# A change to a kernel

A Trainium2 kernel in raw Bass. Each change is traced through the code before it is run; then its result is given, and at the end why.

## The inputs

From the reference program:

~~~python
kernel_name = 'mk_adaln_d1_jaxref_r8_4649f5'
~~~

The reference program's inputs, by name, type and shape:

~~~text
L0_attn_x: float32 [4, 512, 256]
L0_attn_attn_norm_w: float32 [256]
L0_attn_ffn_norm_w: float32 [256]
L0_attn_w_qkv: float32 [768, 256]
L0_attn_w_o: float32 [256, 256]
L0_attn_w_up: float32 [1024, 256]
L0_attn_w_down: float32 [256, 512]
L0_ffn_Wg: float32 [704, 256]
L0_ffn_Wu: float32 [704, 256]
L0_ffn_Wd: float32 [256, 704]
L0_ffn_Wr: float32 [8, 256]
L0_ffn_Ag: float32 [8, 16, 256]
L0_ffn_Bg: float32 [8, 704, 16]
L0_ffn_Au: float32 [8, 16, 256]
L0_ffn_Bu: float32 [8, 704, 16]
L0_ffn_Ad: float32 [8, 16, 704]
L0_ffn_Bd: float32 [8, 256, 16]
L0_c: float32 [4, 256]
L0_wmod: float32 [256, 1536]
~~~

## The kernel

This version passes the check below. Parts that the changes do not touch are left out, as marked.

~~~python
from contextlib import ExitStack
import numpy as np
import concourse.bass as bass
from concourse import mybir
ALU = mybir.AluOpType
ACT = mybir.ActivationFunctionType
F32 = mybir.dt.float32
F32R = mybir.dt.float32r
BF16 = mybir.dt.bfloat16
AX_X = mybir.AxisListType.X
P = 128
B, S, D = 4, 512, 256
KT = D // P
HEADS, HD = 32, 8
BLOCK = S // 4
INTER = 512
# ... lines 17 to 23 left out
GH = 4
HALF = HEADS // 2
GQ = HALF // GH
BLOCKS = S // BLOCK
UNITS = 2 * BLOCKS
AHEAD = 2
PARTS = 3
MROW = PARTS * 32
KS = MROW + GH
# ... lines 33 to 35 left out
TAIL = DFF - FULL
# ... lines 37 to 43 left out
    places, at = {}, 0
# ... lines 45 to 57 left out
    for kt in range(KT):
# ... lines 59 to 72 left out
    pieces, at = [], 0
    for _, src, run in KEPT_RUNS:
# ... lines 75 to 92 left out
    def __init__(self, sem, per_row, before=0):
        self.sem, self.per_row, self.before = sem, per_row, before
    def count(self, row, k, ahead=0):
        return row * self.per_row + (self.before + k + ahead * self.per_row)
# ... lines 97 to 102 left out
def adaln_kernel(nc, x, smalls, wmod, wsplit, wplain, consts, masks, out):
    with ExitStack() as ctx:
        def sb(name, shape, dt=F32):
            return ctx.enter_context(nc.sbuf_tensor(name, shape, dt))
        def signal(name, per_row, before=0):
            return Signal(ctx.enter_context(nc.semaphore(name)), per_row, before)
        w_hi = sb("w_hi", [P, TAIL + SPLIT_COLS], F32R)
        w_lo = sb("w_lo", [P, TAIL + SPLIT_COLS], F32R)
        w_plain = sb("w_plain", [P, PLAIN_COLS])
        const = sb("const", [P, CONST_COLS])
        mask = sb("mask", [P, 3, P], BF16)
# ... lines 114 to 121 stand in the diff
        n_hi = sb("n_hi", [P, KT, S], F32R)
        n_lo = sb("n_lo", [P, KT, S], F32R)
        q_st = sb("q_st", [P, HEADS // GH, S], F32R)
        with nc.sbuf_tensor("k_f", [P, HEADS // GH, S], F32) as k_f:
# ... lines 126 to 132 left out
        arena = sb("arena", [P, 10, S])
        with nc.sbuf_tensor("tile_f", [P, 16, S], F32) as tile_f:
# ... lines 135 to 146 left out
        bank = ctx.enter_context(nc.psum_tensor("bank", [P, 8, S], F32))
        def hi_lo(name):
            at = KEPT[name]
            width = SPLIT[name][1] if name in SPLIT else KT * P
            return w_hi[:, at:at + width], w_lo[:, at:at + width]
        def plain(name):
            at, width = PLAIN[name]
            return w_plain[:, at:at + width]
        def con(name):
            at, width = CONST[name]
            return const[:, at:at + width]
        xc = arena[:, 0:2, :]
        sq = arena[:, 2:4, :]
        v_sb = arena[:, 4:6, :].rearrange("p a (b f) -> p (a b) f", b=2)
        ctx_n = arena[:, 6:8, :]
# ... lines 162 to 165 left out
        silu_out = [arena[:, 2 + i, :] for i in range(2)]
# ... lines 167 to 171 left out
        x_res = tile_f[:, 12:14, :]
# ... lines 173 to 176 left out
        q_ex = [arena_r[:, 4 * i:4 * i + 4, :].rearrange("p g (h s) -> p g h s", h=GH) for i in range(2)]
# ... lines 178 to 195 left out
        tail_stacked = signal("tail_stacked", 0)
        cond_ready = signal("cond_ready", 0)
# ... lines 198 to 204 stand in the diff
                ("std_ready", 2), ("rstd_ready", 2), ("rstd_spread", 2), ("scaled", KT), ("shifted", 1),
# ... lines 206 to 212 stand in the diff
        qk_copied = signal("qk_copied", 4)
        swapped = signal("swapped", 4)
# ... lines 215 to 218 left out
        rope_lo = signal("rope_lo", 4)
# ... lines 220 to 229 left out
        max_done = signal("max_done", 2 * UNITS)
        max_t = signal("max_t", UNITS)
        max_rows = signal("max_rows", UNITS)
        s2_ready = signal("s2_ready", 2 * UNITS)
        exp_done = signal("exp_done", 2 * UNITS)
# ... lines 235 to 241 stand in the diff
        gate_ready = signal("gate_ready", MT)
        up_silu = signal("up_silu", MT)
# ... lines 244 to 266 left out
        ff_prod = signal("ff_prod", FT * VARIANTS)
        ff_hi = signal("ff_hi", FT * VARIANTS)
# ... lines 269 to 275 stand in the diff
        fills = [("s1", 0), ("s1", 1), ("t", 0), ("s1", 2), ("s1", 3), ("t", 1)]
        slot_of = dict(zip(fills, (0, 1, 0, 1, 0, 1)))
        for u in range(UNITS):
            for a in range(2):
                fills += [("s2", 2 * u + a)] + ([("s1", 2 * (u + AHEAD) + a)] if u + AHEAD < UNITS else [])
# ... lines 281 to 285 left out
        def slot(fill):
            at = (2, 4, 0)[slot_of[fill]]
# ... lines 288 to 293 stand in the diff
            tile, step = P // 4, GH * P // 4 + HD
            flat = v_ex[:].rearrange("p j c -> p (j c)")
            whole = flat[:, 0:(GQ - 1) * step + (GH - 1) * tile + HD]
            return bass.AP(whole.tensor, whole.offset, [whole.ap[0], [step, GQ], [tile, GH], [1, HD]])
# ... lines 298 to 302 left out
        def tile_stacked(engine, row, i, ahead):
            engine.wait_ge(stacked[i].sem, stacked[i].count(row, PARTS * GQ * 16, ahead))
        def half_stacked(engine, row, half, ahead):
            for i in (2 * half, 2 * half + 1):
                if i == 3 and row + ahead == 0:
                    engine.wait_ge(first_stacked.sem, PARTS * GQ * 16)
                else:
                    engine.wait_ge(stacked[i].sem, stacked[i].count(row, PARTS * GQ * 16, ahead))
        def stack_parts(engine, i, parts, done=None):
            half, is_k = i // 2, i % 2
            hi, lo = rope_hl[i]
            dest = k_st if is_k else q_st
            for part in parts:
                src = lo if part == (1 if is_k else 2) else hi
                for gq in range(GQ):
                    engine.dma_start(dest[32 * part:32 * part + 32, half * GQ + gq, :].bitcast(F32),
                                     src[32 * gq:32 * gq + 32, :].bitcast(F32))\
                        .then_inc((done or stacked[i]).sem, 16)
        def stack_tile(engine, row, i, ahead):
# ... lines 322 to 326 left out
            engine.wait_ge(rope_lo.sem, rope_lo.count(row, i + 1, ahead))
# ... lines 328 to 336 left out
        def _(sp):
# ... lines 338 to 369 left out
            def highs_back(i):
                half, is_k = i // 2, i % 2
                dest, stack_of = (k_high, k_st) if is_k else (q_high, q_st)
                for gq in range(GQ):
                    src = stack_of[0:32, half * GQ + gq, :]
# ... lines 375 to 411 left out
        def _(pool):
# ... lines 413 to 424 left out
            def spread_keys(row, u, ahead):
                blk, half = u % BLOCKS, u // BLOCKS
                if u in (0, BLOCKS):
                    tile = high_back[2 * half + 1]
                    pool.wait_ge(tile.sem, tile.count(row, GQ * 16, ahead))
                if u >= 2:
                    pool.wait_ge(s1_ready.sem, s1_ready.count(row, 2 * (u - 1), ahead))
                elif ahead:
                    pool.wait_ge(s1_ready.sem, s1_ready.count(row, 2 * UNITS))
                else:
                    pool.wait_ge(high_back[1].sem, GQ * 16)
# ... lines 436 to 439 left out
            def spread_queries(row, u, ahead):
                blk, half = u % BLOCKS, u // BLOCKS
                if u in (0, BLOCKS):
                    tile = stacked[2 * half]
                    pool.wait_ge(tile.sem, tile.count(row, PARTS * GQ * 16, ahead))
                if u >= 2:
# ... lines 446 to 454 stand in the diff
            def spread_values(row, u, ahead):
                blk, half = u % BLOCKS, u // BLOCKS
# ... lines 457 to 460 left out
                elif ahead:
                    pool.wait_ge(pv_done.sem, pv_done.count(row, 2 * UNITS))
                values = v_sb[:, blk, half * P:(half + 1) * P].rearrange("p (g j d) -> p g j d", g=GQ, d=HD)
                nc.gpsimd.tensor_tensor(value_places(), values,
                                        con("one").unsqueeze(2).unsqueeze(3).broadcast_to([P, GQ, GH, HD]),
                                        ALU.mult).then_inc(v_spread.sem, 1)
# ... lines 467 to 473 left out
            def row_steps(row, last):
# ... lines 475 to 483 left out
                if not last:
# ... lines 485 to 489 left out
                    pool.wait_ge(rope_lo.sem, rope_lo.count(row, 4, 1))
# ... lines 491 to 511 left out
            spread_values(0, 0, 0)
            pool.wait_ge(rope_done.sem, 4)
# ... lines 514 to 519 stand in the diff
        @block.scalar
        def _(act):
            act.wait_ge(small_loaded.sem, 16)
            nc.scalar.activation(act_c[:], small[:, 2 * KT:], ACT.Silu).then_inc(cond_ready.sem, 1)
            nc.scalar.preload_act_table(ACT.Sqrt)
# ... lines 525 to 528 left out
            def high_parts(i):
                half, is_k = i // 2, i % 2
                nc.scalar.copy((k_high if is_k else q_high)[:, half, :], rope_hl[i][0].bitcast(F32))\
                    .then_inc(high_back[i].sem, GQ * 16)
            def squares(norm, n, src):
                for t in range(KT):
                    last = nc.scalar.activation(sq[:, t, :], src[:, t, :], ACT.Square)
                last.then_inc(norm.sq_ready.sem, 1)
            def deviation(norm, row, n, ahead):
# ... lines 538 to 554 stand in the diff
                if i >= 2:
                    act.wait_ge(swapped.sem, swapped.count(row, i - 1, ahead))
# ... lines 557 to 564 left out
            def rms_highs(norm, row, ahead):
                for t in range(KT):
                    act.wait_ge(norm.rms_normed.sem, norm.rms_normed.count(row, t + 1, ahead))
                    nc.scalar.copy(n_hi[:, t, :], xc[:, t, :]).then_inc(norm.n_hi_ready.sem, 1)
            def second_norm_highs(row):
# ... lines 570 to 581 stand in the diff
                copy_qk(row, 0, 1)
                nc.scalar.preload_act_table(ACT.Sqrt)
                act.wait_ge(rest.centred.sem, rest.centred.count(row, 1))
                squares(rest, 1, xc)
# ... lines 586 to 598 left out
            def max_to_rows(row, u, ahead):
                blk, half = u % BLOCKS, u // BLOCKS
                act.wait_ge(max_t.sem, max_t.count(row, u + 1, ahead))
                src = slot(("t", u))[MROW:KS, 0, :].rearrange("p (g s) -> p g s", s=P)
# ... lines 603 to 611 left out
            def row_steps(row, last):
                for u in range(UNITS):
                    for a in range(2):
# ... lines 615 to 624 left out
                        else:
                            nc.scalar.activation(prob[a], scores, ACT.Exp, scale=SCALE).then_inc(exp_done.sem, 1)
                        if row == n == 0:
                            max_to_rows(0, 1, 0)
                    if u == 0:
                        act.wait_ge(out_ready.sem, out_ready.count(row, 0))
                        act.wait_ge(front.shifted.sem, front.shifted.count(row, 1))
                        nc.scalar.copy(h[:], h_next[:]).then_inc(h_moved.sem, 1)
# ... lines 633 to 645 left out
                nc.scalar.preload_act_table(ACT.Sqrt)
                for t in range(KT):
                    act.wait_ge(x1_ready.sem, x1_ready.count(row, t + 1))
                    nc.scalar.activation(n_hi[:, t, :], h[:, t, :], ACT.Identity, scale=small[:, KT + t:KT + t + 1])\
                        .then_inc(rest.n_hi_ready.sem, 1)
                squares(rest, 0, h)
                deviation(rest, row, 0, 0)
                nc.scalar.preload_act_table(ACT.Silu)
                act.wait_ge(rest.rstd_spread.sem, rest.rstd_spread.count(row, 1))
                nc.scalar.copy(mlp_rstd, bank[:, rest.where, :]).then_inc(mlp_rstd_ready.sem, 1)
                for m in range(MT):
# ... lines 657 to 659 left out
                    nc.scalar.activation(silu_out[m % 2], gate_scaled[m % 2], ACT.Silu).then_inc(up_silu.sem, 1)
# ... lines 661 to 670 left out
                nc.scalar.activation(l_exp[:], l_exp[:], ACT.Exp).then_inc(l_exp_done.sem, 1)
# ... lines 672 to 696 left out
                act.wait_ge(rest.n_lo_ready.sem, rest.n_lo_ready.count(row, 2 * KT))
# ... lines 698 to 720 left out
                for n in range(4, len(FF_STEPS)):
# ... lines 722 to 724 left out
                    else:
                        gate_silu(n)
# ... lines 727 to 732 stand in the diff
            front_squares(0, 0, 0)
            deviation(front, 0, 0, 0)
# ... lines 735 to 758 left out
            act.wait_ge(rope_lo.sem, 2)
# ... lines 760 to 768 left out
        def _(dve):
            nc.vector.memset(eps_col[:], EPS).then_inc(zeroed.sem, 1)
# ... lines 771 to 777 stand in the diff
                                        AX_X, ALU.add).then_inc(heads_known.sem, 1)
                dve.wait_ge(heads_known.sem, 1)
                nc.vector.tensor_reduce(head_of[:], head_sums[:].rearrange("p g h -> p h g"), AX_X, ALU.add)\
                    .then_inc(heads_known.sem, 1)
            def front_columns():
                dve.wait_ge(mod_ready.sem, 1)
                cols = slice(0, 2 * KT)
                nc.vector.tensor_copy(mod_all[:, cols, :], mod_ps(0)[:, cols, :]).then_inc(mod_steps.sem, 1)
                dve.wait_ge(mod_steps.sem, 1)
                part = mod_all[:, KT:2 * KT, :]
                nc.vector.tensor_scalar(part, part, 1.0, None, ALU.add).then_inc(mod_steps.sem, 1)
                dve.wait_ge(mod_steps.sem, 2)
            def other_columns_copied():
                dve.wait_ge(mod_ready.sem, 2)
                cols = slice(2 * KT, 6 * KT)
                nc.vector.tensor_copy(mod_all[:, cols, :], mod_ps(0)[:, cols, :]).then_inc(mod_steps.sem, 1)
            def other_columns():
                dve.wait_ge(mod_steps.sem, 3)
                part = mod_all[:, 4 * KT:5 * KT, :]
                nc.vector.tensor_scalar(part, part, 1.0, None, ALU.add).then_inc(mod_steps.sem, 1)
                for n, c in enumerate((2, 5)):
                    part = mod_all[:, c * KT:(c + 1) * KT, :]
                    sign = gate_tmp[:, n * KT * B:(n + 1) * KT * B].rearrange("p (t b) -> p t b", b=B)
                    nc.vector.tensor_scalar(sign, part, 0.0, 2.0, ALU.is_ge, ALU.mult).then_inc(mod_steps.sem, 1)
                    dve.wait_ge(mod_steps.sem, 5 + 4 * n)
                    nc.vector.scalar_tensor_tensor(part, part, -1.0, part, ALU.mult, ALU.max).then_inc(mod_steps.sem, 1)
                    dve.wait_ge(mod_steps.sem, 6 + 4 * n)
                    nc.vector.tensor_scalar(part, part, 0.25, None, ALU.max).then_inc(mod_steps.sem, 1)
                    dve.wait_ge(mod_steps.sem, 7 + 4 * n)
                    nc.vector.scalar_tensor_tensor(part, sign, -1.0, part, ALU.add, ALU.mult).then_inc(mod_steps.sem, 1)
# ... lines 808 to 822 left out
            def centre(norm, row, ahead, to, src):
                dve.wait_ge(norm.mean_ready.sem, norm.mean_ready.count(row, 1, ahead))
                for t in range(KT):
                    last = nc.vector.tensor_tensor(to[:, t, :], src[:, t, :], bank[:, norm.where, :], ALU.subtract)
                last.then_inc(norm.centred.sem, 1)
# ... lines 828 to 837 stand in the diff
                    dve.wait_ge(norm.n_hi_ready.sem, norm.n_hi_ready.count(row, n * KT + t + 1, ahead))
                    nc.vector.tensor_tensor(n_lo[:, t, :], xc[:, t, :], n_hi[:, t, :].bitcast(F32), ALU.subtract)\
                        .then_inc(norm.n_lo_ready.sem, 1)
# ... lines 841 to 859 stand in the diff
                n_lows(front, row, 0, ahead)
            def rope_sin(row, i, ahead):
                dve.wait_ge(swapped.sem, swapped.count(row, i + 1, ahead))
                if i >= 2:
                    dve.wait_ge(rope_lo.sem, rope_lo.count(row, i - 1, ahead))
# ... lines 865 to 871 left out
            def rope_low(row, i, ahead):
                dve.wait_ge(rope_hi.sem, rope_hi.count(row, i + 1, ahead))
                nc.vector.tensor_tensor(rope_hl[i][1], roped[:, i % 2, :], rope_hl[i][0].bitcast(F32),
                                        ALU.subtract).then_inc(rope_lo.sem, 1)
            def second_keys():
                dve.wait_ge(high_back[1].sem, GQ * 16)
                dve.wait_ge(k_spread.sem, 1)
                nc.vector.tensor_tensor(k_wide[:, 1], k_high[:, 0, P:2 * P].bitcast(F32)
                                        .unsqueeze(1).broadcast_to([P, GH, P]),
                                        head_of[:].unsqueeze(2).broadcast_to([P, GH, P]), ALU.mult)\
                    .then_inc(k_spread.sem, 1)
            def front_rope(row):
                centre(rest, row, 0, xc, h)
# ... lines 885 to 891 stand in the diff
                rope_low(row, 1, 1)
# ... lines 893 to 896 left out
            def unit_max(row, u, ahead):
                if u:
                    dve.wait_ge(max_t.sem, max_t.count(row, u, ahead))
                for a in range(2):
                    n = 2 * u + a
                    dve.wait_ge(s1_ready.sem, s1_ready.count(row, n + 1, ahead))
                    nc.vector.tensor_reduce(neg_max[:, 2 * a:2 * a + 2, MROW:KS],
                                            slot(("s1", n)).rearrange("p a (h s) -> p a h s", s=P),
# ... lines 905 to 912 stand in the diff
                    dve.wait_ge(pv_done.sem, pv_done.count(row, 2 * u + 2))
                    if u == 0:
                        dve.wait_ge(stored.sem, stored.count(row, 0))
                    else:
                        dve.wait_ge(ctx_done.sem, ctx_done.count(row, u))
# ... lines 918 to 921 left out
                    last.then_inc(ctx_done.sem, 1)
                for u in range(UNITS):
                    if not is_last and u == 5:
                        variance(0, row)
                    if u + AHEAD < UNITS:
                        unit_max(row, u + AHEAD, 0)
                    if row == 0 and u == 2:
                        chunk_low(LATE_CHUNK)
# ... lines 930 to 953 stand in the diff
                    dve.wait_ge(up_ready.sem, up_ready.count(row, m + 1))
                    if m >= 2:
                        dve.wait_ge(up_silu.sem, up_silu.count(row, m - 1))
                    nc.vector.tensor_tensor(gate_scaled[m % 2], mlp_rstd, bank[:, up_bank(m, 0), :], ALU.mult)\
# ... lines 958 to 967 left out
                if not is_last:
# ... lines 969 to 989 stand in the diff
                    front_rope(row)
# ... lines 991 to 1052 left out
                def ff_product(n):
# ... lines 1054 to 1060 left out
                    up = bank[:, 3 + 2 * (m % 2), :] if width == P else bank[TAIL:P, 2 + 2 * (m % 2), :]
# ... lines 1062 to 1088 left out
                if not is_last:
                    unit_max(row, 0, 1)
                for k in range(2):
# ... lines 1092 to 1111 stand in the diff
            other_columns_copied()
            other_columns()
# ... lines 1114 to 1128 left out
            rope_sin(0, 3, 0)
            unit_max(0, 0, 0)
# ... lines 1131 to 1138 stand in the diff
        @block.tensor
        def _(pe):
            def normed(w, width, cols, to, high_ready=None, low_ready=None):
                wh, wl = w
# ... lines 1143 to 1152 left out
            def mean(norm, row, ahead):
                pe.wait_ge(x_loaded.sem, x_loaded.count(row, 16, ahead))
                if ahead:
                    pe.wait_ge(out_ready.sem, out_ready.count(row, 0))
# ... lines 1157 to 1159 left out
                last.then_inc(norm.mean_ready.sem, 1)
# ... lines 1161 to 1166 left out
            def mean_squares(norm, row, n, ahead):
                pe.wait_ge(norm.sq_ready.sem, norm.sq_ready.count(row, n + 1, ahead))
                for kt in range(KT):
                    for j in range(S // P):
                        for c in range(0, P, 32):
                            last = nc.tensor.matmul(bank[c:c + 32, norm.where, j:j + 1],
                                                    sq[:, kt, j * P + c:j * P + c + 32], con("mean")[:, 0:1],
                                                    start=kt == j == 0, stop=kt == KT - 1, skip_group_check=True)
                last.then_inc(norm.square_mean.sem, 1)
            def spread_rstd(norm, row, n, ahead):
# ... lines 1177 to 1181 left out
                last.then_inc(norm.rstd_spread.sem, 1)
# ... lines 1183 to 1188 left out
            def project_qk(row, i, ahead, high_ready=None, low_ready=None):
                first = (i // 2) * P + (i % 2) * D
                if i >= 2:
                    pe.wait_ge(qk_copied.sem, qk_copied.count(row, i - 1, ahead))
                normed(hi_lo("qk"), 2 * D, slice(first, first + P), bank[:, 3 + i % 2, :], high_ready,
                       low_ready)\
                    .then_inc(qk_proj.sem, 1)
            def project_v(i):
                wv = hi_lo("v")
                for blk in (2 * i, 2 * i + 1):
                    to = bank[:, 7 if i == 0 else 1, (blk % 2) * D:(blk % 2 + 1) * D]
                    for kt in range(KT):
                        rows = slice(kt * S + blk * P, kt * S + (blk + 1) * P)
                        feats = slice(kt * D, (kt + 1) * D)
                        nh = n_hi[:].rearrange("p t s -> p (t s)")[:, rows]
                        nl = n_lo[:].rearrange("p t s -> p (t s)")[:, rows]
                        nc.tensor.matmul(to, nl, wv[0][:, feats], start=kt == 0, stop=False)
                        nc.tensor.matmul(to, nh, wv[1][:, feats], start=False, stop=False)
                        last = nc.tensor.matmul(to, nh, wv[0][:, feats], start=False, stop=kt == KT - 1)
                last.then_inc(v_proj.sem, 1)
            def front_projections(row):
                def high_ready(kt):
                    pe.wait_ge(front.n_hi_ready.sem, front.n_hi_ready.count(row, kt + 1, 1))
                def low_ready(kt):
                    pe.wait_ge(front.n_lo_ready.sem, front.n_lo_ready.count(row, kt + 1, 1))
                second_mean(row, 0)
                project_qk(row, 0, 1, high_ready, low_ready)
# ... lines 1216 to 1225 stand in the diff
                swap(row, 2, 1)
            def fill(row, kind, n, ahead):
# ... lines 1228 to 1245 left out
            def scores_for_max(row, n, ahead):
                u, a = n // 2, n % 2
                blk, half = u % BLOCKS, u // BLOCKS
                if a == 0:
                    pe.wait_ge(k_spread.sem, k_spread.count(row, u + 1, ahead))
                    if u in (0, BLOCKS):
                        tile = high_back[2 * half]
                        pe.wait_ge(tile.sem, tile.count(row, GQ * 16, ahead))
# ... lines 1254 to 1271 left out
            def row_steps(row, is_last):
                def shifted_scores(n):
                    u, a = n // 2, n % 2
                    blk, half = u % BLOCKS, u // BLOCKS
# ... lines 1276 to 1289 left out
                def contexts(n):
                    u, a = n // 2, n % 2
                    if a == 0:
# ... lines 1293 to 1295 left out
                        else:
                            pe.wait_ge(out_ready.sem, out_ready.count(row, 0))
                    halves = u + AHEAD >= UNITS and a == 0
                    if halves:
                        pe.wait_ge(exp_half.sem, exp_half.count(row, u + AHEAD - UNITS + 1))
                    else:
                        pe.wait_ge(exp_done.sem, exp_done.count(row, n + 1))
                    for j in range(2):
                        if halves and j:
                            pe.wait_ge(exp_done.sem, exp_done.count(row, n + 1))
                        for kind in range(2):
                            for hh in range(GH):
# ... lines 1308 to 1310 left out
                                last = nc.tensor.matmul(tile, weights, prob[a][:, at:at + P],
                                                        start=a == j == kind == 0, stop=a == j == 1,
                                                        skip_group_check=True)
# ... lines 1314 to 1317 left out
                for u in range(UNITS):
# ... lines 1319 to 1327 left out
                    if not is_last:
                        if u == 2:
                            mean(front, row, 1)
                        elif u == 4:
# ... lines 1332 to 1363 stand in the diff
                    if m == 0:
                        mean_squares(rest, row, 0, 0)
                if not is_last:
                    spread_rstd(front, row, 1, 1)
                pe.wait_ge(hidden_done.sem, hidden_done.count(row, 3))
                pe.wait_ge(x1_ready.sem, x1_ready.count(row, KT))
# ... lines 1370 to 1383 left out
                def ffn_high(kt):
                    pe.wait_ge(rest.n_hi_ready.sem, rest.n_hi_ready.count(row, KT + kt + 1))
                def ffn_low(kt):
                    pe.wait_ge(rest.n_lo_ready.sem, rest.n_lo_ready.count(row, KT + kt + 1))
# ... lines 1388 to 1434 left out
                def lora(m, v):
# ... lines 1436 to 1440 left out
                    for i, (name, where) in enumerate(zip(("bg", "bu"), gate_banks[m % 2])):
                        wh, wl = hi_lo(name)
# ... lines 1443 to 1445 left out
                        if i and m == FT - 1:
                            wh, wl = w_hi[:, 0:2 * TAIL], w_lo[:, 0:2 * TAIL]
# ... lines 1448 to 1452 left out
                def down(m, v):
# ... lines 1454 to 1457 left out
                    if v == 0:
                        wh, wl = hi_lo("wd")
                        places = [(bank[:, 6 + t, :], slice(m * D + t * P, m * D + (t + 1) * P)) for t in range(KT)]
                    else:
                        wh, wl = hi_lo("ad")
# ... lines 1463 to 1507 left out
                if not is_last:
                    pe.wait_ge(ff_prod.sem, ff_prod.count(row, len(FF_STEPS)))
                    scores_for_max(row, 1, 1)
                down(FT - 1, 1)
# ... lines 1512 to 1521 stand in the diff
                    for kt in range(KT):
                        for r in range(0, P, 32):
                            at = kt * 6 * D + c * P + r
# ... lines 1525 to 1540 left out
            def high_ready(kt):
                pe.wait_ge(front.n_hi_ready.sem, kt + 1)
            def low_ready(kt):
                pe.wait_ge(front.n_lo_ready.sem, kt + 1)
# ... lines 1545 to 1580 left out
def _constants():
# ... lines 1582 to 1589 left out
    head = np.zeros((P, GH))
    for part in range(PARTS):
# ... lines 1592 to 1595 left out
    before = np.tile((np.arange(E)[None, :] < np.arange(E)[:, None]).reshape(1, -1), (P, 1))
# ... lines 1597 to 1600 left out
def kernel(**inputs):
# ... lines 1602 to 1613 left out
    plain = {"o": _tiles(a["attn_w_o"]), "down": _tiles(a["attn_w_down"]),
             "bd": a["ffn_Bd"].transpose(0, 2, 1).reshape(E * R, D), "r": _tiles(a["ffn_Wr"])}
# ... lines 1616 to 1636 left out
~~~

## The check

Each version is built for the chip and then run in the instruction-level simulator with its race detector on. The run must end, and the outputs must be finite and agree with the reference within bounds. A version can fail by a data race, a semaphore race, a deadlock, NaN or inf, wrong values, a read of memory that it has not written, or a refusal by the build. The simulator fills memory that was never written with NaN and refuses most reads of bytes that still belong to an earlier tile.

## Change 1, to the kernel above

~~~diff
--- before.py
+++ after.py
@@ -114,8 +114,7 @@
         small = sb("small", [P, 2 * KT + KT * B])
         act_c = sb("act_c", [P, KT * B])
         mod_all = sb("mod_all", [P, 6 * KT, B])
-        mod = sb("mod", [P, 6 * KT])
-        front_mod = sb("front_mod", [P, 2 * KT])
+        begun = sb("begun", [P, 1])
         gate_tmp = sb("gate_tmp", [P, 2 * KT * B])
         h_next = sb("h_next", [P, KT, S])
         h = sb("h", [P, KT, S])
@@ -198,7 +197,6 @@
         mod_ready = signal("mod_ready", 0)
         mod_steps = signal("mod_steps", 0)
         zeroed = signal("zeroed", 0)
-        mod_row = signal("mod_row", 1)
         front, rest = [Norm(
             [signal(f"{name}_{what}", per_row) for what, per_row in (
                 ("mean_ready", 1), ("centred", 1), ("sq_ready", 2), ("square_mean", 2),
@@ -206,7 +204,6 @@
                 ("rms_normed", KT), ("n_hi_ready", inputs * KT), ("n_lo_ready", inputs * KT))],
             sb(f"{name}_std", [P, S // P]), sb(f"{name}_rstd", [P, S // P]), where)
             for name, inputs, where in (("front", 1, 7), ("rest", 2, 2))]
-        front_mod_ready = signal("front_mod_ready", 1)
         h_moved = signal("h_moved", 1)
         res_loaded = signal("res_loaded", 16)
         qk_proj = signal("qk_proj", 4)
@@ -235,7 +232,7 @@
         den_done = signal("den_done", UNITS)
         pv_done = signal("pv_done", 2 * UNITS)
         ctx_done = signal("ctx_done", UNITS)
-        o_proj = signal("o_proj", KT)
+        o_proj = signal("o_proj", 2 * KT)
         x1_ready = signal("x1_ready", KT)
         up_ready = signal("up_ready", MT)
         mlp_rstd_ready = signal("mlp_rstd_ready", 1)
@@ -269,7 +266,7 @@
         ff_lo = signal("ff_lo", FT * VARIANTS)
         ff_used = signal("ff_used", FT * VARIANTS - 2)
         z_ready = signal("z_ready", 2)
-        z_steps = signal("z_steps", 3)
+        z_steps = signal("z_steps", 2)
         y_ready = signal("y_ready", 1)
         out_ready = signal("out_ready", 1, before=1)
         stored = signal("stored", 16, before=16)
@@ -288,6 +285,10 @@
             return bank[:, at:at + 2, :]
         def up_bank(m, part):
             return (3, 5, 0, 3)[m] + part
+        def columns(row, c):
+            return mod_all[:, c * KT:(c + 1) * KT, row:row + 1].rearrange("p c b -> p (c b)")
+        def out_bank(half, t):
+            return bank[:, ((0, 1), (2, 5))[half][t], 0:S // 2]
         def mod_ps(where):
             return bank[:, where, 0:6 * KT * B].rearrange("p (c b) -> p c b", b=B)
         def value_places():
@@ -446,9 +447,7 @@
                     pool.wait_ge(s2_ready.sem, s2_ready.count(row, 2 * (u - 1)))
                 pool.wait_ge(max_rows.sem, max_rows.count(row, u + 1, ahead))
                 src = q_st[0:KS, half * GQ:(half + 1) * GQ, blk * P:(blk + 1) * P].bitcast(F32)
-                nc.gpsimd.tensor_tensor(q_ex[u % 2][0:KS, :, 0, :], src,
-                                        con("head")[0:KS, 0:1].unsqueeze(2).broadcast_to([KS, GQ, P]), ALU.mult)
-                for hh in range(1, GH):
+                for hh in range(GH):
                     last = nc.gpsimd.tensor_scalar(q_ex[u % 2][0:KS, :, hh, :], src,
                                                    con("head")[0:KS, hh:hh + 1], 1.0, ALU.mult, ALU.mult)
                 last.then_inc(q_spread.sem, 1)
@@ -514,6 +513,7 @@
             spread_queries(0, 0, 0)
             pool.wait_ge(k_spread.sem, 2)
             spread_keys(0, 2, 0)
+            pool.wait_ge(rope_lo.sem, 4)
             unit_begun(0, 1, 0)
             for row in range(B):
                 row_steps(row, row == B - 1)
@@ -538,17 +538,17 @@
                 act.wait_ge(norm.square_mean.sem, norm.square_mean.count(row, n + 1, ahead))
                 nc.scalar.activation(norm.std[:], bank[:, norm.where, 0:S // P], ACT.Sqrt, bias=eps_col[:])\
                     .then_inc(norm.std_ready.sem, 1)
-            def shift(norm, row, ahead, to, src, columns):
+            def shift(norm, row, ahead, to, src, shifts):
                 for t in range(KT):
                     act.wait_ge(norm.scaled.sem, norm.scaled.count(row, t + 1, ahead))
-                    last = nc.scalar.activation(to[:, t, :], src[:, t, :], ACT.Identity, bias=columns[:, t:t + 1])
+                    last = nc.scalar.activation(to[:, t, :], src[:, t, :], ACT.Identity, bias=shifts[:, t:t + 1])
                 last.then_inc(norm.shifted.sem, 1)
                 act.wait_ge(norm.shifted.sem, norm.shifted.count(row, 1, ahead))
             def front_squares(row, n, ahead):
                 if n == 0:
                     act.wait_ge(front.centred.sem, front.centred.count(row, 1, ahead))
                 else:
-                    shift(front, row, ahead, h_next, h_next, front_mod[:, 0:KT])
+                    shift(front, row, ahead, h_next, h_next, columns(row + ahead, 0))
                 squares(front, n, h_next)
             def copy_qk(row, i, ahead):
                 act.wait_ge(qk_proj.sem, qk_proj.count(row, i + 1, ahead))
@@ -570,12 +570,12 @@
                 for t in range(KT):
                     act.wait_ge(rest.scaled.sem, rest.scaled.count(row, t + 1))
                     nc.scalar.activation(n_hi[:, t, :], xc[:, t, :], ACT.Identity,
-                                         bias=mod[:, 3 * KT + t:3 * KT + t + 1]).then_inc(rest.n_hi_ready.sem, 1)
+                                         bias=columns(row, 3)[:, t:t + 1]).then_inc(rest.n_hi_ready.sem, 1)
             def second_norm_shift(row):
                 for t in range(KT):
                     act.wait_ge(rest.n_lo_ready.sem, rest.n_lo_ready.count(row, KT + t + 1))
                     last = nc.scalar.activation(xc[:, t, :], xc[:, t, :], ACT.Identity,
-                                                bias=mod[:, 3 * KT + t:3 * KT + t + 1])
+                                                bias=columns(row, 3)[:, t:t + 1])
                 last.then_inc(rest.shifted.sem, 1)
             def front_projections(row):
                 rms_highs(front, row, 1)
@@ -727,6 +727,7 @@
                         product_high(n - 1)
                 product_high(len(FF_STEPS) - 1)
                 if not last:
+                    nc.scalar.preload_act_table(ACT.Exp)
                     for u in range(AHEAD):
                         max_to_rows(row, u, 1)
             act.wait_ge(zeroed.sem, 1)
@@ -771,7 +772,7 @@
             for w in (w_hi, w_lo):
                 nc.vector.memset(w[:, 0:TAIL].bitcast(F32), 0.0).then_inc(tail_stacked.sem, 1)
             nc.vector.memset(l_max[:], 0.0).then_inc(stored.sem, 16)
-            nc.vector.memset(mod[:], 0.0).then_inc(out_ready.sem, 1)
+            nc.vector.memset(begun[:], 0.0).then_inc(out_ready.sem, 1)
             def head_columns():
                 dve.wait_ge(const_loaded.sem, 16)
                 nc.vector.tensor_reduce(head_sums[:], con("ident").rearrange("p (g h d) -> p g h d", h=GH, d=HD),
@@ -828,10 +829,10 @@
             def inverse(norm, row, n, ahead):
                 dve.wait_ge(norm.std_ready.sem, norm.std_ready.count(row, n + 1, ahead))
                 nc.vector.reciprocal(norm.rstd[:], norm.std[:]).then_inc(norm.rstd_ready.sem, 1)
-            def scale(norm, row, n, ahead, to, src, columns, done):
+            def scale(norm, row, n, ahead, to, src, factors, done):
                 dve.wait_ge(norm.rstd_spread.sem, norm.rstd_spread.count(row, n + 1, ahead))
                 for t in range(KT):
-                    nc.vector.scalar_tensor_tensor(to[:, t, :], src[:, t, :], columns[:, t:t + 1],
+                    nc.vector.scalar_tensor_tensor(to[:, t, :], src[:, t, :], factors[:, t:t + 1],
                                                    bank[:, norm.where, :], ALU.mult, ALU.mult).then_inc(done.sem, 1)
             def n_lows(norm, row, n, ahead):
                 for t in range(KT):
@@ -841,19 +842,15 @@
             def second_norm_lows(row):
                 for t in range(KT):
                     dve.wait_ge(rest.n_hi_ready.sem, rest.n_hi_ready.count(row, KT + t + 1))
-                    nc.vector.scalar_tensor_tensor(n_lo[:, t, :], xc[:, t, :], mod[:, 3 * KT + t:3 * KT + t + 1],
+                    nc.vector.scalar_tensor_tensor(n_lo[:, t, :], xc[:, t, :], columns(row, 3)[:, t:t + 1],
                                                    n_hi[:, t, :].bitcast(F32), ALU.add, ALU.subtract)\
                         .then_inc(rest.n_lo_ready.sem, 1)
             def variance(n, row):
                 dve.wait_ge(front.square_mean.sem, front.square_mean.count(row, n + 1, 1))
                 nc.vector.tensor_scalar(front.std[:], bank[:, front.where, 0:S // P], EPS, None, ALU.add)\
                     .then_inc(front.std_ready.sem, 1)
-            def front_modulation(row, ahead):
-                nc.vector.tensor_copy(front_mod[:], mod_all[:, 0:2 * KT, bass.ds(row + ahead, 1)]
-                                      .rearrange("p c b -> p (c b)")).then_inc(front_mod_ready.sem, 1)
             def front_scale(row, ahead):
-                dve.wait_ge(front_mod_ready.sem, front_mod_ready.count(row, 1, ahead))
-                scale(front, row, 0, ahead, h_next, h_next, front_mod[:, KT:2 * KT], front.scaled)
+                scale(front, row, 0, ahead, h_next, h_next, columns(row + ahead, 1), front.scaled)
             def front_rms(row, ahead):
                 dve.wait_ge(front.shifted.sem, front.shifted.count(row, 1, ahead))
                 scale(front, row, 1, ahead, xc, h_next, small[:, 0:KT], front.rms_normed)
@@ -885,7 +882,7 @@
                 rope_sin(row, 0, 1)
                 inverse(rest, row, 1, 0)
                 rope_add(row, 0, 1)
-                scale(rest, row, 1, 0, xc, xc, mod[:, 4 * KT:5 * KT], rest.scaled)
+                scale(rest, row, 1, 0, xc, xc, columns(row, 4), rest.scaled)
                 rope_low(row, 0, 1)
                 rope_sin(row, 1, 1)
                 rope_add(row, 1, 1)
@@ -905,8 +902,6 @@
                                             AX_X, ALU.max, negate=True).then_inc(max_done.sem, 1)
             def row_steps(row, is_last):
                 dve.wait_ge(out_ready.sem, out_ready.count(row, 0))
-                nc.vector.tensor_copy(mod[:], mod_all[:, :, bass.ds(row, 1)].rearrange("p c b -> p (c b)"))\
-                    .then_inc(mod_row.sem, 1)
                 def normalise(u):
                     blk, half = u % BLOCKS, u // BLOCKS
                     acc = bank[:, 6, 0:2 * P]
@@ -930,24 +925,27 @@
                     if not is_last:
                         if u == 0:
                             dve.wait_ge(front.shifted.sem, front.shifted.count(row, 1))
-                            front_modulation(row, 1)
                         elif u == 3:
                             centre(front, row, 1, h_next, h_next)
                         elif u == 6:
                             front_scale(row, 1)
                     normalise(u)
-                if not is_last:
-                    variance(1, row)
                 dve.wait_ge(h_moved.sem, h_moved.count(row, 1))
-                for t in range(KT):
-                    dve.wait_ge(o_proj.sem, o_proj.count(row, t + 1))
-                    nc.vector.tensor_tensor(h[:, t, :], h[:, t, :], bank[:, t, :], ALU.add).then_inc(x1_ready.sem, 1)
+                for half in range(2):
+                    tokens = slice(half * S // 2, (half + 1) * S // 2)
+                    for t in range(KT):
+                        dve.wait_ge(o_proj.sem, o_proj.count(row, half * KT + t + 1))
+                        last = nc.vector.tensor_tensor(h[:, t, tokens], h[:, t, tokens], out_bank(half, t), ALU.add)
+                        if half:
+                            last.then_inc(x1_ready.sem, 1)
                 for t in range(KT):
                     dve.wait_ge(x1_ready.sem, x1_ready.count(row, t + 1))
                     dve.wait_ge(rest.n_hi_ready.sem, rest.n_hi_ready.count(row, t + 1))
                     nc.vector.scalar_tensor_tensor(n_lo[:, t, :], h[:, t, :], small[:, KT + t:KT + t + 1],
                                                    n_hi[:, t, :].bitcast(F32), ALU.mult, ALU.subtract)\
                         .then_inc(rest.n_lo_ready.sem, 1)
+                if not is_last:
+                    variance(1, row)
                 inverse(rest, row, 0, 0)
                 dve.wait_ge(mlp_rstd_ready.sem, mlp_rstd_ready.count(row, 1))
                 def scale_gate(m):
@@ -969,21 +967,20 @@
                     dve.wait_ge(rest.n_lo_ready.sem, rest.n_lo_ready.count(row, KT))
                     front_rms(row, 1)
                 dve.wait_ge(res_loaded.sem, res_loaded.count(row, 16))
-                dve.wait_ge(mod_row.sem, mod_row.count(row, 1))
                 for t in range(KT):
-                    nc.vector.scalar_tensor_tensor(x_res[:, t, :], h[:, t, :], mod[:, 2 * KT + t:2 * KT + t + 1],
+                    nc.vector.scalar_tensor_tensor(x_res[:, t, :], h[:, t, :], columns(row, 2)[:, t:t + 1],
                                                    x_res[:, t, :], ALU.mult, ALU.add).then_inc(residual_ready.sem, 1)
                 for t in range(KT):
                     dve.wait_ge(residual_ready.sem, residual_ready.count(row, t + 1))
                     dve.wait_ge(down_ready.sem, down_ready.count(row, t + 1))
-                    nc.vector.scalar_tensor_tensor(h[:, t, :], bank[:, t, :], mod[:, 2 * KT + t:2 * KT + t + 1],
+                    nc.vector.scalar_tensor_tensor(h[:, t, :], bank[:, t, :], columns(row, 2)[:, t:t + 1],
                                                    mlp_rstd, ALU.mult, ALU.mult).then_inc(down_scaled.sem, 1)
                     dve.wait_ge(down_scaled.sem, down_scaled.count(row, t + 1))
                     nc.vector.tensor_tensor(h[:, t, :], h[:, t, :], x_res[:, t, :], ALU.add).then_inc(x2_ready.sem, 1)
                 if is_last:
                     centre(rest, row, 0, xc, h)
                     inverse(rest, row, 1, 0)
-                    scale(rest, row, 1, 0, xc, xc, mod[:, 4 * KT:5 * KT], rest.scaled)
+                    scale(rest, row, 1, 0, xc, xc, columns(row, 4), rest.scaled)
                     second_norm_lows(row)
                 else:
                     dve.wait_ge(front.n_lo_ready.sem, front.n_lo_ready.count(row, KT, 1))
@@ -1092,20 +1089,17 @@
                     dve.wait_ge(z_ready.sem, z_ready.count(row, k + 1))
                     nc.vector.tensor_tensor(silu_out[k], picks_t[2 + k], bank[:, k, :], ALU.mult)\
                         .then_inc(z_steps.sem, 1)
-                dve.wait_ge(z_steps.sem, z_steps.count(row, 2))
-                nc.vector.tensor_tensor(silu_out[0], silu_out[0], silu_out[1], ALU.add).then_inc(z_steps.sem, 1)
                 if not is_last:
                     unit_max(row, 1, 1)
                 dve.wait_ge(y_ready.sem, y_ready.count(row, 1))
                 for t in range(KT):
                     last = nc.vector.scalar_tensor_tensor(pair_tmp[t], bank[:, 6 + t, :],
-                                                          mod[:, 5 * KT + t:5 * KT + t + 1], h[:, t, :],
+                                                          columns(row, 5)[:, t:t + 1], h[:, t, :],
                                                           ALU.mult, ALU.add)
                 last.then_inc(out_ready.sem, 1)
             head_columns()
             centre(front, 0, 0, h_next, h_next)
             front_columns()
-            front_modulation(0, 0)
             inverse(front, 0, 0, 0)
             front_scale(0, 0)
             chunk_low(0)
@@ -1131,8 +1125,8 @@
             rope_low(0, 2, 0)
             rope_add(0, 3, 0)
             second_keys()
+            unit_max(0, 1, 0)
             rope_low(0, 3, 0)
-            unit_max(0, 1, 0)
             chunk_low(2)
             for row in range(B):
                 row_steps(row, row == B - 1)
@@ -1216,10 +1210,10 @@
                 second_mean(row, 1)
                 project_qk(row, 1, 1)
                 swap(row, 0, 1)
+                project_qk(row, 2, 1)
                 mean_squares(rest, row, 1, 0)
-                project_qk(row, 2, 1)
+                project_v(0)
                 spread_rstd(rest, row, 1, 0)
-                project_v(0)
                 swap(row, 1, 1)
                 project_v(1)
                 project_qk(row, 3, 1)
@@ -1332,32 +1326,48 @@
                             mean_squares(front, row, 0, 1)
                         elif u == 5:
                             spread_rstd(front, row, 0, 1)
-                        elif u == 7:
-                            mean_squares(front, row, 1, 1)
                 pe.wait_ge(plain_loaded.sem, 9 * 16)
                 pe.wait_ge(tail_stacked.sem, 4)
                 for c in range(1, len(CHUNKS)):
                     pe.wait_ge(chunk_lo[c].sem, 1)
-                for kt in range(KT):
-                    pe.wait_ge(ctx_done.sem, ctx_done.count(row, (kt + 1) * BLOCKS))
+                for kt, units, half in ((0, BLOCKS, 0), (0, BLOCKS, 1), (1, BLOCKS + BLOCKS // 2, 0), (1, UNITS, 1)):
+                    pe.wait_ge(ctx_done.sem, ctx_done.count(row, units))
                     for t in range(KT):
-                        last = nc.tensor.matmul(bank[:, t, :], plain("o")[:, kt * D + t * P:kt * D + (t + 1) * P],
-                                                ctx_n[:, kt, :], start=kt == 0, stop=kt == KT - 1)
+                        last = nc.tensor.matmul(out_bank(half, t), plain("o")[:, kt * D + t * P:kt * D + (t + 1) * P],
+                                                ctx_n[:, kt, half * S // 2:(half + 1) * S // 2], start=kt == 0,
+                                                stop=kt == KT - 1)
                         if kt == KT - 1:
                             last.then_inc(o_proj.sem, 1)
-                def mlp_high(kt):
-                    pe.wait_ge(rest.n_hi_ready.sem, rest.n_hi_ready.count(row, kt + 1))
-                def mlp_low(kt):
-                    pe.wait_ge(rest.n_lo_ready.sem, rest.n_lo_ready.count(row, kt + 1))
+                if not is_last:
+                    mean_squares(front, row, 1, 1)
+                def first_up():
+                    wh, wl = hi_lo("up")
+                    at = [[slice(kt * 2 * INTER + part * INTER, kt * 2 * INTER + part * INTER + P) for part in range(2)]
+                          for kt in range(KT)]
+                    to = [bank[:, up_bank(0, part), :] for part in range(2)]
+                    for kt in range(KT):
+                        pe.wait_ge(rest.n_hi_ready.sem, rest.n_hi_ready.count(row, kt + 1))
+                        for part in range(2):
+                            nc.tensor.matmul(to[part], wl[:, at[kt][part]], n_hi[:, kt, :], start=kt == 0, stop=False,
+                                             skip_group_check=True)
+                            nc.tensor.matmul(to[part], wh[:, at[kt][part]], n_hi[:, kt, :], start=False, stop=False,
+                                             skip_group_check=True)
+                    for kt in range(KT):
+                        pe.wait_ge(rest.n_lo_ready.sem, rest.n_lo_ready.count(row, kt + 1))
+                        for part in range(2):
+                            last = nc.tensor.matmul(to[part], wh[:, at[kt][part]], n_lo[:, kt, :], start=False,
+                                                    stop=kt == KT - 1, skip_group_check=True)
+                    return last
                 for m in range(MT):
                     if m == 2:
                         pe.wait_ge(x1_ready.sem, x1_ready.count(row, KT))
                     if m == 3:
                         pe.wait_ge(hidden_done.sem, hidden_done.count(row, 1))
-                    for part in range(2):
+                    if m == 0:
+                        last = first_up()
+                    for part in range(2) if m else ():
                         last = normed(hi_lo("up"), 2 * INTER, slice(part * INTER + m * P, part * INTER + (m + 1) * P),
-                                      bank[:, up_bank(m, part), :],
-                                      *((mlp_high, mlp_low) if m == part == 0 else ()))
+                                      bank[:, up_bank(m, part), :])
                         if m == 1 and part == 0:
                             spread_rstd(rest, row, 0, 0)
                     last.then_inc(up_ready.sem, 1)
@@ -1512,10 +1522,11 @@
                 down(FT - 1, 2)
                 if not is_last:
                     second_scores_for_max(row, 1)
-                pe.wait_ge(z_steps.sem, z_steps.count(row, 3))
-                for t in range(KT):
-                    last = nc.tensor.matmul(bank[:, 6 + t, :], plain("bd")[:, t * P:(t + 1) * P], silu_out[0],
-                                            start=False, stop=True, skip_group_check=True)
+                for k in range(2):
+                    pe.wait_ge(z_steps.sem, z_steps.count(row, k + 1))
+                    for t in range(KT):
+                        last = nc.tensor.matmul(bank[:, 6 + t, :], plain("bd")[:, t * P:(t + 1) * P], silu_out[k],
+                                                start=False, stop=k == 1, skip_group_check=True)
                 last.then_inc(y_ready.sem, 1)
             def modulate(columns, where):
                 for c in columns:
~~~

### Trace

1. Hunks in order.
 - Buffers: `mod` and `front_mod` go, `begun` [P,1] comes.
 - Signals: `mod_row` and `front_mod_ready` go; `o_proj` becomes 4 per row, `z_steps` 2.
 - Helpers: `columns(row, c)` on `mod_all`; `out_bank` on banks 0, 1, 2, 5, columns 0:256.
 - Pool: `spread_queries` uses `tensor_scalar` for all four heads; a new wait on `rope_lo` 4.
 - ACT: biases come from `columns`; an Exp preload is added.
 - DVE: memset of `begun`; renamed parameters; copies dropped; x1 added in token halves; `variance(1, row)` moved later; the z sum dropped; `unit_max(0, 1, 0)` moved before `rope_low(0, 3, 0)`.
 - PE: `front_projections` reordered; front `mean_squares` 1 moved from u == 7 to after the o projection; o projection split by token half; `first_up`; y accumulated over two k.

2. `columns`: is the slice legal and written before it is read? `mod_all` is [P, 6*KT, B], and `row:row + 1` leaves [P, 2, 1], merged to [P, 2] with step B. A `[:, t:t + 1]` slice is a [P,1] scalar. Rows reach `row + ahead` = 3 at most, since the ahead calls sit under `not is_last`. For columns 0 and 1, `dve.wait_ge(mod_steps.sem, 2)` precedes `front_scale(0, 0)`, and ACT follows through `front.scaled`. For column 3, DVE waits `mod_steps` 3 and ACT waits `rest.scaled`. For columns 2 and 5 the last write raises `mod_steps` to 12. The reads in `row_steps` come after DVE has waited for its own later increments, such as `x1_ready`, on a strict FIFO engine. The parameters named `columns` in `shift` and `scale` are renamed, so nothing shadows the helper. Closed.

3. `begun` carries the initial `out_ready` increment that `before=1` counts. It is never read. Closed.

4. Pool: for hh = 0 the new `tensor_scalar` has the operands already used for hh = 1..3, [KS, GQ, P] with a [KS,1] scalar. Legal.

5. Start order: can `pool.wait_ge(rope_lo.sem, 4)` deadlock? DVE reaches `rope_low(0, 3, 0)` after `unit_max(0, 1, 0)`, which needs `max_t` 1 and `s1_ready` 3 and 4. The scores for u = 1 need `k_spread` 2, which `second_keys()` supplies just before on DVE. Pool's earlier `spread_keys(0, 2, 0)` needs only `s1_ready` 2. The remaining PE and ACT start lines are left out. No printed line makes a cycle.

6. o projection: order (kt, units, half) is (0,4,0), (0,4,1), (1,6,0), (1,8,1). Half 0 covers tokens 0:256, which are blocks 0 and 1, so units 4 and 5 finish it at `ctx_done` 6. The increments come as half 0 t = 0, 1 and then half 1 t = 0, 1, so 4 per row; DVE waits `half * KT + t + 1`, that is 1 to 4. Each bank holds one group, so the `start` at kt = 0 clears no other group's bits.

7. Are banks 2 and 5 free before and after? Before: `contexts` waits for the last `exp_done`, so the scores in banks 0 to 5 have been read. After: bank 2 is next written by `mean_squares(rest, row, 0, 0)`, which waits on `rest.sq_ready`; ACT raises that after `x1_ready` 2, which follows DVE's reads of both banks. Bank 5 is `up_bank(1, 0)`, written after that same PE wait. Banks 0 and 1 wait for `x1_ready` at m == 2. Closed.

8. x1: only half 1 raises `x1_ready`, twice per row, matching KT. Half 0 of the same t is an earlier DVE instruction on a strict FIFO queue. Closed.

9. `first_up`: banks 3 and 4, `start` only on the first matmul of each, `stop` on the last n_lo one. The weight columns kt*1024 + part*512 are those that `normed` took for m = 0 with the width 2 * INTER. `for part in range(2) if m else ()` is empty for m = 0, and `last` is set. Closed.

10. Moved `mean_squares(front, row, 1, 1)`: it reads `sq`, written by ACT in `front_squares(row, 1, 1)` and announced by `front.sq_ready` 2. The same `sq` (arena planes 2 and 3) is written next by `squares(rest, 0, h)`. What keeps ACT from overwriting `sq` while PE reads it? ACT's printed sequence is: `act.wait_ge(x1_ready.sem, x1_ready.count(row, t + 1))`, the `n_hi` activations, then `squares(rest, 0, h)`. `squares` contains no wait.

11. Before the change, PE issued the front squares at u == 7, ahead of every o projection matmul. TensorE matmuls complete in program order, by the Trainium skill's page "TensorE: Matmul & The Clock Gate", so `o_proj` implied that the read of `sq` had ended. The path `o_proj`, DVE add, `x1_ready`, ACT then ordered the overwrite.

12. After the change, the four `o_proj` increments sit on matmuls issued before the front `mean_squares`. For row 0: `o_proj` reaches 4, DVE adds half 1 and raises `x1_ready` to 2, ACT writes `n_hi` and then `sq`. None of these waits for `front.square_mean`. Could DVE carry the order through `variance(1, row)`, which does wait for `front.square_mean`? It too has moved, behind the x1 adds and the `n_lo` loop, so `x1_ready` precedes it. Even in its old place before the adds it would have supplied the edge; now it does not.

13. Could another edge serve? `rest.n_hi_ready` goes from ACT to PE, the wrong way. `mlp_rstd_ready` and `rest.std_ready` come later. ACT lines 633 to 645 are left out; a wait there on `front.square_mean` would close it, but no printed line shows one, and the old order needed none. The read is 2 * 4 * 4 = 16 matmuls over both planes, unordered with two ACT writes of the same planes. It arises in rows 0 to 2, where `not is_last` holds.

14. Bank 7 for the moved squares: the old contents were read by `front_scale`, and `front.sq_ready` 2 follows `front.scaled` through ACT's shift. Closed. No deadlock either: PE's wait needs only DVE's u = 6 work and ACT's squares, which the old order already obtained before the o projection.

15. `front_projections`: `project_qk(row, 2, 1)` waits on `qk_copied` 1, which ACT raises before its squares. `project_v(0)` writes bank 7 after `project_qk(row, 0, 1, ...)` waited on n_hi and n_lo, so the front rstd in bank 7 has been read. `spread_rstd` still follows `mean_squares` in bank 2. Closed.

16. z: PE now reads `silu_out[0]` and `silu_out[1]`, waiting `z_steps` 1 and 2. The sum over k accumulates in banks 6 and 7 without `start`, so the result is the same sum. ACT's next-row work waits on `out_ready` at u == 0, after `y_ready`. Closed.

17. Weighing: one fault stands, in steps 10 to 13. ACT's squares of the second norm overwrite `sq` with nothing ordering them after PE's moved front squares. The missing edge is there on every schedule, so the race detector should report it in row 0, before any value is compared. The residual doubt is the left-out ACT lines. The forecast is a data race on `sq`.

Verdict before the run: it fails with a data race (chance of passing: 20 in 100).

### Result

The version failed with a data race.

~~~text
RaceCondition: Single-core race (core 0)
WRITE(arena) without proper synchronization with prior op READ(arena) which is PE instruction #685, but this WRITE is only synchronized with PE instructions through #684.
Prior Instruction I-4200 :  PE Matmult wait:S[front_sq_ready]>=4 out=[dt.float32@bank_set+3584:[[4096, 32], [1, 1]]] in=[dt.float32@const_set+1152:[[1477, 128], [1, 1]], dt.float32@arena_set+1024:[[5120, 128], [1, 32]]] start_tensor_calc=True stop_tensor_calc=False tile_size=(128, 32) tile_position=(0, 0) 
Current Instruction I-975 : ACT Activation out=[dt.float32@arena_set+1024:[[5120, 128], [1, 512]]] in=[dt.float32@h_set:[[1024, 128], [1, 512]], 0, 1, 0] func=ActivationFunctionType.Square 
~~~

## Trying a fix

Steps 10 to 13 found this. PE #685 is the first moved front square matmul, waiting `front_sq_ready` 4; ACT's I-975 is the `Square` into arena plane 2, ordered only through #684. ACT needs a wait for `front.square_mean` 4 in row 0.

~~~diff
--- before.py
+++ after.py
@@ -649,4 +649,6 @@
                     nc.scalar.activation(n_hi[:, t, :], h[:, t, :], ACT.Identity, scale=small[:, KT + t:KT + t + 1])\
                         .then_inc(rest.n_hi_ready.sem, 1)
+                if not last:
+                    act.wait_ge(front.square_mean.sem, front.square_mean.count(row, 2, 1))
                 squares(rest, 0, h)
                 deviation(rest, row, 0, 0)
~~~

`front.square_mean` rises on the last of the 16 reading matmuls, so the wait orders both ACT writes after them. PE issues those matmuls before `first_up` and needs only `front.sq_ready`, likely raised by ACT earlier, so no cycle shows. The next increment follows later ACT squares, hence follows the wait. The last row skips it, having no front squares. A fault hidden behind this one, in the moved `variance(1, row)` or in left-out lines, is the remaining risk. Chance of passing: 84 in 100.

The patched version passed the check.

The pass confirms that the added wait cures the race and that no deadlock follows; the patched version was not run on a chip. It gives up the overlap of ACT's second-norm squares with PE's front squares. "the 16 reading matmuls" is false: 2 * 4 * 4 = 32. "needs only `front.sq_ready`" omits PE's earlier o-projection waits. ACT's earlier raise was a guess at left-out lines. `variance(1, row)` before the x1 adds would also order the pair.

## Why change 1 failed

The deciding rule comes from the message and the Trainium skill's big-picture page: engines run independently and only semaphores order them. Before the change, PE's queue order and `variance(1, row)` ahead of the adds each put the read of `sq` before `x1_ready`; after it neither does. A chip could therefore sum squares of the second norm's input into the front variance; not run.

The trace in hindsight. The forecast before the first run was right, and steps 10 to 13 decided it.

Step 2 is false in "nothing shadows the helper": the parameter of PE's `def modulate(columns, where):` shadows it there, without harm, since that function loops over its own argument. Step 13 is false in "2 * 4 * 4 = 16 matmuls": the product is 32. Steps 10 and 14 give "`front.sq_ready` 2" as the count within the row; for row 0 with ahead 1 the semaphore value is 0 + 2 + 2 = 4. Step 16 is too broad in "ACT's next-row work waits on `out_ready` at u == 0": in the printed ACT loop the exponentials of unit 0 come before that wait.

The doubt over ACT's left-out lines is settled: nothing there ordered the pair. Step 5 rested partly on left-out start lines; the patched version keeps that order and passed, so no deadlock lies there. The pass showed no second fault.

To carry over. When a PE read is moved behind matmuls whose semaphore later releases the buffer's next writer, check that the writer still waits for something raised at or after the moved read. Check also whether a wait on another engine that supplied the edge indirectly was moved in the same change.
